# A change to a kernel

A Trainium2 kernel in Tile for eight cores. Each change is traced through the code before it is run; then its result is given, and at the end why.

## The inputs

From the reference program:

~~~python
kernel_name = 'mk_adaln_ffn_d1_seqx_r4_b1276e'
~~~

The reference program's inputs, by name, type and shape, before any split over the cores:

~~~text
x: bfloat16 [4, 512, 512]
fside_BxSxS_0: bfloat16 [4, 512, 512]
cond_512: bfloat16 [4, 128]
L0_cond_w: bfloat16 [512]
L0_cond_u: bfloat16 [512]
L0_ffn_gate_w: bfloat16 [32, 512]
L0_ffn_bias_corr: bfloat16 [32]
L0_ffn_up_w: bfloat16 [32, 256, 512]
L0_ffn_down_w: bfloat16 [32, 512, 256]
L0_ffn_shared_up_w: bfloat16 [1024, 512]
L0_ffn_shared_down_w: bfloat16 [512, 1024]
~~~

## The kernel

This version passes the check below.

~~~python
import numpy as np
from concourse import mybir
import concourse.bass as bass
from concourse.libnrt import ArmIdentity, get_dma_mask_from_physical
A = mybir.AluOpType
AF = mybir.ActivationFunctionType
BF = mybir.dt.bfloat16
F16 = mybir.dt.float16
F32 = mybir.dt.float32
I32 = mybir.dt.int32
ALL = [list(range(8))]
CORES = ("core_a", "core_b", "hbm")
LN_FLOOR = float(np.log(1e-8))
NT = 2048
DUMP = NT + 1
def input_shard_spec():
    return {
        "x": (("core_a", "core_b"), "hbm", None),
        "fside_BxSxS_0": (("core_a", "core_b"), None, None),
        "cond_512": (("core_a", "core_b"), None),
        "L0_ffn_up_w": (CORES, None, None),
        "L0_ffn_down_w": (CORES, None, None),
    }
def _consts():
    p = np.arange(128)
    ident = np.eye(128)
    notlater = -(p[:, None] >= p[None, :]).astype(np.float64)
    cb = np.concatenate([ident, notlater, np.ones((128, 128))], 1)
    hi = np.arange(32).repeat(4)[None].repeat(128, 0)
    lo = np.arange(8).repeat(4)[None].repeat(128, 0)
    tok = (np.arange(16)[None, :, None] * 128 + p[:, None, None] + 1).repeat(4, 2).reshape(128, 64)
    sel = np.zeros((128, 4, 128))
    for g in range(4):
        sel[p, g, g * 32 + p // 4] = 1
    blk = np.zeros((128, 16, 4))
    blk[p, :, p % 4] = 1
    ch = np.concatenate([hi, lo, sel.reshape(128, 512), blk.reshape(128, 64), tok], 1)
    tiny = -(np.arange(32) + 1) * 1e-30
    reset = np.ones((4, 16))
    reset[:, 0] = 0
    dump = DUMP + p[:, None] + 128 * (np.arange(8) // 4)[None, :]
    cf = np.concatenate([tiny[None].repeat(128, 0), reset.reshape(1, 64).repeat(128, 0), dump], 1)
    half = np.zeros((2, 128, 258))
    half[0, :, :256] = np.arange(256)
    half[1, :, :256] = 255 - np.arange(256)
    half[1, :, 256] = 1
    half[0, :, 257] = 1
    return cb, ch, cf, half
def kernel(tc, ins, outs):
    nc = tc.nc
    out = outs[0]
    pa_of = {arm.logical: arm.pa for arm in (ArmIdentity(k, n=128) for k in range(128))}
    ins = {k: v[tuple(slice(None) for _ in v.shape)] for k, v in ins.items()}
    cb_np, ch_np, cf_np, half_np = _consts()
    cb_d = nc.inline_tensor(cb_np.astype(mybir.dt.np(BF)), name="cb")
    ch_d = nc.inline_tensor(ch_np.astype(np.float16), name="ch")
    cf_d = nc.inline_tensor(cf_np.astype(np.float32), name="cf")
    half_d = nc.inline_tensor(half_np.astype(mybir.dt.np(BF)), name="halfc")
    x, fs, cond = ins["x"], ins["fside_BxSxS_0"], ins["cond_512"]
    w_i, u_i = ins["L0_cond_w"], ins["L0_cond_u"]
    gate, bias = ins["L0_ffn_gate_w"], ins["L0_ffn_bias_corr"]
    up_w, dn_w = ins["L0_ffn_up_w"], ins["L0_ffn_down_w"]
    sup, sdn = ins["L0_ffn_shared_up_w"], ins["L0_ffn_shared_down_w"]
    PE, ACT, DVE, POOL = (
        mybir.EngineType.PE, mybir.EngineType.Activation, mybir.EngineType.DVE, mybir.EngineType.Pool,
    )
    with (
        tc.sbuf_pool(name="sb", bufs=1) as sb,
        tc.psum_pool(name="ps", bufs=1) as ps,
        tc.tile_pool(name="dr", bufs=1, space=bass.MemoryType.DRAM) as dr,
        tc.manual_schedule(engines={PE, ACT, DVE, POOL, mybir.EngineType.SP}),
    ):
        nc.scalar.preload_act_table_set("natural_log_exp_and_others")
        pid = nc.sync.partition_id()
        hsel = nc.sync.snap(pid % 2)
        fo = sb.tile([128, 2, 512], BF, name="fo")
        fm = sb.tile([128, 2, 512], BF, name="fm")
        xs = sb.tile([128, 2, 512], BF, name="xs")
        hc = sb.tile([128, 258], BF, name="hc")
        flag = sb.tile([128, 2], F32, name="flag")
        cb = sb.tile([128, 384], BF, name="cb_s")
        ch = sb.tile([128, 736], F16, name="ch_s")
        val = sb.tile([128, 2, 64], F16, name="val")
        cf = sb.tile([128, 104], F32, name="cf_s")
        cond_b = sb.tile([128, 128], BF, name="cond_b")
        wu = sb.tile([8, 128], BF, name="wu")
        gw = sb.tile([32, 512], BF, name="gw")
        bias_b = sb.tile([128, 32], BF, name="bias_b")
        nc.scalar.dma_start(out=cond_b[:], in_=cond.to_broadcast([128, 128]))
        nc.scalar.dma_start(out=wu[0:4, :], in_=w_i.rearrange("(c p) -> c p", p=128))
        nc.scalar.dma_start(out=cb[:], in_=cb_d[:, :])
        nc.sync.dma_start(
            out=fo[:], in_=fs[0, bass.ds((1 - hsel) * 256, 256), :].rearrange("(a p) d -> p a d", p=128)
        )
        nc.sync.dma_start(out=hc[:], in_=half_d[bass.ds(hsel, 1), :, :].rearrange("o p f -> (o p) f"))
        nc.sync.dma_start(
            out=fm[:], in_=fs[0, bass.ds(hsel * 256, 256), :].rearrange("(a p) d -> p a d", p=128)
        )
        nc.sync.dma_start(out=xs[:], in_=x[0].rearrange("(a p) d -> p a d", p=128))
        nc.gpsimd.dma_start(out=wu[4:8, :], in_=u_i.rearrange("(c p) -> c p", p=128))
        nc.sync.dma_start(out=gw[:], in_=gate[:, :])
        nc.sync.dma_start(out=bias_b[:], in_=bias.unsqueeze(0).to_broadcast([128, 32]))
        ident, nlater, ones_b = cb[:, 0:128], cb[:, 128:256], cb[:, 256:384]
        sup_n = sb.tile([128, 8, 512], BF, name="sup_n")
        sdn_n = sb.tile([128, 4, 1024], BF, name="sdn_n")
        up_n = [sb.tile([128, 2, 512], BF, name=f"up_n{e}") for e in range(4)]
        dn_n = [sb.tile([128, 4, 256], BF, name=f"dn_n{e}") for e in range(4)]
        nc.sync.dma_start(out=sup_n[:], in_=sup[:, :].rearrange("(a p) d -> p a d", p=128))
        for e in range(4):
            nc.sync.dma_start(out=up_n[e][:], in_=up_w[e].rearrange("(a p) d -> p a d", p=128))
            nc.sync.dma_start(out=dn_n[e][:], in_=dn_w[e].rearrange("(a p) d -> p a d", p=128))
        nc.sync.dma_start(out=cf[:], in_=cf_d[:, :])
        nc.sync.dma_start(out=ch[:], in_=ch_d[:, 0:736])
        nc.sync.dma_start(out=val[:, 0, :], in_=ch_d[:, 736:800])
        yd = dr.tile([NT + 1 + 256, 512], BF, name="yd")
        parts = [dr.tile([NT + 1 + 256, 512], BF, name=f"part{g}") for g in range(2)]
        zer = sb.tile([128, 2, 512], BF, name="zer")
        wrm = sb.tile([128, 256], BF, name="wrm")
        nc.vector.memset(wrm[:], 0.0)
        w_ps = ps.tile([128, 256], F32, name="w_ps", tag="tr", bufs=2)
        for q in range(12):
            nc.tensor.matmul(w_ps[:], lhsT=wrm[:, 0:128], rhs=wrm[:], start=True, stop=True)
        nc.gpsimd.memset(zer[:], 0.0)
        nc.sync.dma_start(out=yd[DUMP : DUMP + 256, :].rearrange("(a p) d -> p a d", p=128), in_=zer[:])
        def clear(eng, g, q):
            r0 = 1 + 256 * q
            eng.dma_start(out=parts[g][r0 : r0 + 256, :].rearrange("(a p) d -> p a d", p=128), in_=zer[:])
        nc.sync.dma_start(out=sdn_n[:], in_=sdn[:, :].rearrange("(a p) d -> p a d", p=128))
        for q in range(7):
            clear(nc.sync, 0, q)
        s0 = sb.tile([128, 4], F32, name="s0")
        tfv = sb.tile([128, 1], F32, name="tfv")
        mixv = sb.tile([128, 2], F32, name="mixv")
        lmix = sb.tile([128, 2], F32, name="lmix")
        ewc = sb.tile([128, 4], F32, name="ewc")
        ucol = sb.tile([128, 4], F32, name="ucol")
        c30 = sb.tile([128, 1], F32, name="c30")
        nc.vector.memset(c30[:], 30.0)
        lndc = sb.tile([128, 4], F32, name="lndc")
        dcol = sb.tile([128, 4], F32, name="dcol")
        nc.vector.reduce_sum(out=s0[:, 0:1], in_=cond_b[:], axis=mybir.AxisListType.X)
        nc.vector.tensor_scalar(out=s0[:, 1:2], in0=s0[:, 0:1], scalar1=-1.0, scalar2=80.0, op0=A.mult, op1=A.min)
        nc.scalar.activation(s0[:, 2:3], s0[:, 1:2], AF.Exp)
        wu_ps = ps.tile([128, 8], BF, name="wu_ps", tag="sm")
        nc.tensor.transpose(wu_ps[:], wu[:], ident[0:8, 0:8])
        nc.scalar.activation(ewc[:], wu_ps[:, 0:4], AF.Exp)
        for q in range(4):
            nc.tensor.matmul(w_ps[:], lhsT=wrm[:, 0:128], rhs=wrm[:], start=True, stop=True)
        nc.vector.tensor_scalar(out=s0[:, 3:4], in0=s0[:, 2:3], scalar1=1.0, scalar2=None, op0=A.add)
        nc.vector.reciprocal(tfv[:], s0[:, 3:4])
        nc.vector.tensor_scalar(out=mixv[:, 0:1], in0=tfv[:], scalar1=0.5, scalar2=0.5, op0=A.mult, op1=A.add)
        nc.vector.tensor_scalar(out=mixv[:, 1:2], in0=tfv[:], scalar1=0.2, scalar2=0.8, op0=A.mult, op1=A.add)
        nc.scalar.activation(lmix[:], mixv[:], AF.Ln)
        nc.vector.tensor_scalar(out=ucol[:], in0=wu_ps[:, 4:8], scalar1=-1.0, scalar2=30.0, op0=A.mult, op1=A.add)
        nc.vector.tensor_scalar(out=lndc[:], in0=ewc[:], scalar1=-1.0, scalar2=lmix[:, 0:1], op0=A.mult, op1=A.add)
        nc.vector.tensor_scalar(out=lndc[:], in0=lndc[:], scalar1=-1e4, scalar2=None, op0=A.max)
        nc.scalar.activation(dcol[:], lndc[:], AF.Exp)
        jl = sb.tile([128, 4, 256], F32, name="jl")
        def d_jl(c, eng):
            eng.tensor_scalar(out=jl[:, c, :], in0=hc[:, 0:256], scalar1=lndc[:, c : c + 1], scalar2=None, op0=A.mult)
        nc.vector.tensor_copy(out=flag[:], in_=hc[:, 256:258])
        d_jl(0, nc.vector)
        fill = [w_ps]
        def keep_warm(n):
            for q in range(n):
                nc.tensor.matmul(fill[0][:], lhsT=wrm[:, 0:128], rhs=wrm[:], start=True, stop=True)
        idf = sb.tile([128, 128], F32, name="idf")
        ko_ps = ps.tile([128, 4, 256], BF, name="ko_ps", tag="tr", bufs=2)
        km_ps = ps.tile([128, 4, 256], BF, name="km_ps", tag="st", bufs=3)
        k_ps = ps.tile([128, 4, 256], BF, name="k_ps", tag="st", bufs=3)
        x_ps = ps.tile([128, 4, 256], BF, name="x_ps", tag="st", bufs=3)
        kmn = sb.tile([128, 2, 512], BF, name="kmn")
        xcl = sb.tile([128, 2, 512], BF, name="xcl")
        def flip(dst, src):
            for c in range(4):
                for a in range(2):
                    nc.tensor.transpose(
                        dst[:, c, a * 128 : a * 128 + 128], src[:, a, c * 128 : c * 128 + 128], ident
                    )
        flip(ko_ps, fo)
        arg = sb.tile([128, 4, 256], F32, name="arg")
        pw = sb.tile([128, 4, 256], F32, name="pw")
        car = sb.tile([128, 4, 2], F32, name="car")
        carF = sb.tile([128, 4, 2], F32, name="carF")
        fb = sb.tile([128, 2, 4, 2, 256], F32, name="fb", tag="b16b")
        fw, bw = fb[:, 0], fb[:, 1]
        so = sb.tile([128, 2, 4, 2, 256], F32, name="so", tag="b16c")
        src, own = so[:, 0], so[:, 1]
        work = sb.tile([128, 2, 4, 256], F32, name="work")
        lsg, eu = work[:, 0], work[:, 1]
        zz = sb.tile([128, 4, 256], F32, name="zz")
        y32 = sb.tile([128, 4, 256], F32, name="y32")
        y16 = sb.tile([128, 4, 256], BF, name="y16")
        kc = sb.tile([128, 4, 256], BF, name="kc")
        gT = sb.tile([128, 4, 32], F32, name="gT")
        def d_arg(c):
            nc.vector.scalar_tensor_tensor(arg[:, c, :], ko_ps[:, c, :], 30.0, jl[:, c, :], A.min, A.add)
            nc.scalar.activation(pw[:, c, :], arg[:, c, :], AF.Exp, accum_out=car[:, c, 1:2])
        def d_car(c0, n=2):
            for c in range(c0, c0 + n):
                nc.vector.scalar_tensor_tensor(
                    arg[:, c, :], pw[:, c, :], 1.0, ko_ps[:, c, :], A.mult, A.mult, accum_out=car[:, c, 0:1]
                )
            cs = slice(c0, c0 + n)
            nc.vector.tensor_scalar(out=carF[:, cs], in0=car[:, cs], scalar1=flag[:, 0:1], scalar2=None, op0=A.mult)
            nc.vector.scalar_tensor_tensor(
                bw[:, cs, :, 255], car[:, cs], flag[:, 1:2], dcol[:, cs].unsqueeze(2).to_broadcast([128, n, 2]),
                A.mult, A.mult,
            )
        def a_src(c0, n=2):
            cs = slice(c0, c0 + n)
            nc.scalar.activation(src[:, cs, 1, :], km_ps[:, cs, :], AF.Exp)
        def a_kc(c0):
            nc.scalar.copy(kc[:, c0 : c0 + 2, :], k_ps[:, c0 : c0 + 2, :])
        def a_eu(c):
            nc.scalar.activation(eu[:, c, :], k_ps[:, c, :], AF.Relu, scale=-1.0, bias=ucol[:, c : c + 1])
            nc.scalar.activation(eu[:, c, :], eu[:, c, :], AF.Exp, scale=-1.0, bias=c30[:])
        def a_lsg(c0):
            cs = slice(c0, c0 + 2)
            nc.scalar.activation(lsg[:, cs], x_ps[:, cs], AF.Exp, scale=-1.0)
            nc.scalar.activation(lsg[:, cs], lsg[:, cs], AF.Ln, bias=1.0)
        def p_src(c):
            nc.gpsimd.tensor_tensor(out=src[:, c, 0, :], in0=src[:, c, 1, :], in1=kc[:, c, :], op=A.mult)
        def p_own(c):
            nc.gpsimd.tensor_tensor(out=own[:, c, 0, :], in0=eu[:, c, :], in1=kc[:, c, :], op=A.mult)
        def p_add(c, n):
            other = eu[:, c, :] if n else own[:, c, 0, :]
            nc.gpsimd.tensor_tensor(out=own[:, c, n, :], in0=other, in1=fw[:, c, n, :], op=A.add)
        def scan_f(c, n):
            nc.vector.tensor_tensor_scan(
                fw[:, c, n, :], dcol[:, c : c + 1].to_broadcast([128, 256]), src[:, c, n, :], carF[:, c, n : n + 1],
                A.mult, A.add,
            )
        def scan_b(c, n):
            nc.vector.tensor_tensor_scan(
                bw[:, c, n, 254::-1], src[:, c, n, 255:0:-1], dcol[:, c : c + 1].to_broadcast([128, 255]),
                bw[:, c, n, 255:256], A.add, A.mult,
            )
        sums = {}
        def add_up(c, n):
            t = ps.tile([128, 256], F32, name=f"sum{n}", tag=f"acc{n}")
            sums[c, n] = t
            terms = (own, bw)
            for q, term in enumerate(terms):
                nc.tensor.matmul(t[:], lhsT=idf[:], rhs=term[:, c, n, :], start=(q == 0), stop=(q == len(terms) - 1))
        lg_ps = ps.tile([128, 2, 32], F32, name="lg_ps", tag="sm")
        yst = {}
        def d_zz(c):
            nc.vector.scalar_tensor_tensor(zz[:, c, :], arg[:, c, :], LN_FLOOR, lsg[:, c, :], A.max, A.add)
            nc.scalar.activation(zz[:, c, :], zz[:, c, :], AF.Exp, scale=-1.0, bias=lmix[:, 1:2])
        def d_y(c, total=None):
            total = sums[c, 0][:] if total is None else total
            nc.vector.tensor_tensor(out=y32[:, c, :], in0=total, in1=zz[:, c, :], op=A.mult)
            for a in range(2):
                nc.tensor.matmul(
                    lg_ps[:, a, :], lhsT=y32[:, c, a * 128 : a * 128 + 128], rhs=gT[:, c, :],
                    start=(c == 0 and a == 0), stop=(c == 3 and a == 1), skip_group_check=True,
                )
            nc.scalar.copy(y16[:, c, :], y32[:, c, :])
        def y_flip(c):
            if c == 0:
                yst[0] = ps.tile([128, 2, 512], BF, name="y_ps", tag="st", bufs=3)
            for a in range(2):
                nc.tensor.transpose(
                    yst[0][:, a, c * 128 : c * 128 + 128], y16[:, c, a * 128 : a * 128 + 128], ident
                )
        supT = sb.tile([128, 4, 1024], BF, name="supT")
        sdnT = sb.tile([128, 8, 512], BF, name="sdnT")
        upT = [sb.tile([128, 4, 256], BF, name=f"upT{e}") for e in range(4)]
        dnT = [sb.tile([128, 2, 512], BF, name=f"dnT{e}") for e in range(4)]
        def evict(eng, dst, tp):
            if eng is nc.scalar:
                nc.scalar.copy(dst, tp)
            else:
                nc.vector.tensor_copy(out=dst, in_=tp)
        def w_sup(c):
            tp = ps.tile([128, 1024], BF, name="tp", tag="tr", bufs=2)
            for q in range(8):
                nc.tensor.transpose(tp[:, q * 128 : q * 128 + 128], sup_n[:, q, c * 128 : c * 128 + 128], ident)
            return tp
        def w_sup_out(c, tp, eng=nc.scalar):
            evict(eng, supT[:, c, :], tp[:])
        def w_sdn(q2, eng=nc.scalar):
            tp = ps.tile([128, 2, 512], BF, name="tp", tag="tr", bufs=2)
            for q in range(2):
                for c in range(4):
                    hq = 2 * q2 + q
                    nc.tensor.transpose(
                        tp[:, q, c * 128 : c * 128 + 128], sdn_n[:, c, hq * 128 : hq * 128 + 128], ident
                    )
            evict(eng, sdnT[:, 2 * q2 : 2 * q2 + 2, :], tp[:])
        def w_up(e, eng=nc.scalar):
            tp = ps.tile([128, 4, 256], BF, name="tp", tag="tr", bufs=2)
            for c in range(4):
                for h in range(2):
                    nc.tensor.transpose(
                        tp[:, c, h * 128 : h * 128 + 128], up_n[e][:, h, c * 128 : c * 128 + 128], ident
                    )
            evict(eng, upT[e][:], tp[:])
        def w_dn(e, eng=nc.scalar):
            tp = ps.tile([128, 2, 512], BF, name="tp", tag="tr", bufs=2)
            for h in range(2):
                for c in range(4):
                    nc.tensor.transpose(
                        tp[:, h, c * 128 : c * 128 + 128], dn_n[e][:, c, h * 128 : h * 128 + 128], ident
                    )
            evict(eng, dnT[e][:], tp[:])
        keep_warm(3)
        d_arg(0)
        nc.vector.tensor_scalar(out=kmn[:], in0=fm[:], scalar1=30.0, scalar2=None, op0=A.min)
        flip(km_ps, kmn)
        d_jl(1, nc.vector)
        d_arg(1)
        flip(k_ps, fm)
        nc.gpsimd.tensor_copy(out=idf[:], in_=ident)
        d_jl(2, nc.gpsimd)
        d_jl(3, nc.gpsimd)
        d_car(0, 1)
        a_src(0, 1)
        a_kc(0)
        a_src(1, 1)
        a_eu(0)
        a_eu(1)
        p_src(0)
        p_own(0)
        scan_f(0, 1)
        p_add(0, 1)
        p_src(1)
        nc.vector.tensor_scalar(out=xcl[:], in0=xs[:], scalar1=-80.0, scalar2=None, op0=A.max)
        keep_warm(6)
        flip(x_ps, xcl)
        keep_warm(8)
        g_ps = ps.tile([128, 4, 32], BF, name="g_ps", tag="tr", bufs=2)
        for c in range(4):
            nc.tensor.transpose(g_ps[:, c, :], gw[:, c * 128 : c * 128 + 128], ident[0:32, 0:32])
        scan_b(0, 1)
        d_car(1, 1)
        d_arg(2)
        d_arg(3)
        add_up(0, 1)
        a_lsg(0)
        nc.scalar.copy(gT[:], g_ps[:])
        a_src(2)
        scan_f(0, 0)
        p_add(0, 0)
        p_own(1)
        scan_b(0, 0)
        add_up(0, 0)
        nc.scalar.activation(arg[:, 0, :], sums[0, 1][:], AF.Ln)
        a_kc(2)
        a_eu(2)
        d_car(2)
        fill[0] = ps.tile([128, 256], F32, name="f_ps", tag="tr", bufs=2)
        keep_warm(4)
        tps = {}
        for c in range(1, 4):
            scan_f(c, 1)
            p_add(c, 1)
            if c == 1:
                p_src(2)
            scan_b(c, 1)
            d_zz(c - 1)
            if c == 1:
                a_eu(3)
                a_lsg(2)
            add_up(c, 1)
            if c > 1:
                tps[c - 2] = w_sup(c - 2)
                y_flip(c - 2)
                w_sup_out(c - 2, tps[c - 2])
            scan_f(c, 0)
            if c < 3:
                p_add(c, 0)
                p_own(c + 1)
            if c < 2:
                p_src(c + 2)
            nc.scalar.activation(arg[:, c, :], sums[c, 1][:], AF.Ln)
            if c < 3:
                keep_warm(2)
            d_y(c - 1)
            scan_b(c, 0)
            if c < 3:
                add_up(c, 0)
        nc.vector.tensor_tensor(out=own[:, 3, 0, :], in0=own[:, 3, 0, :], in1=fw[:, 3, 0, :], op=A.add)
        d_zz(3)
        y_flip(2)
        tps[2] = w_sup(2)
        nc.vector.tensor_tensor(out=own[:, 3, 0, :], in0=own[:, 3, 0, :], in1=bw[:, 3, 0, :], op=A.add)
        keep_warm(2)
        d_y(3, own[:, 3, 0, :])
        w_sup_out(2, tps[2])
        y_flip(3)
        ysend = sb.tile([128, 2, 512], BF, name="ysend")
        ydv = yd[1 : NT + 1, :].rearrange("(r a p) d -> p r a d", r=8, a=2)
        wall = sb.tile([128, 8, 2, 4], F32, name="wall")
        wsend = sb.tile([128, 8, 2, 4], F32, name="wsend")
        r1 = sb.tile([128, 2, 32], F32, name="r1")
        sc = sb.tile([128, 2, 32], F32, name="sc")
        scc = sb.tile([128, 2, 8, 4], F32, name="scc")
        nc.vector.tensor_scalar(out=r1[:], in0=lg_ps[:], scalar1=-1.0, scalar2=80.0, op0=A.mult, op1=A.min)
        nc.vector.tensor_copy(out=ysend[:, 0, :], in_=yst[0][:, 0, :])
        nc.scalar.activation(r1[:], r1[:], AF.Exp)
        nc.scalar.activation(r1[:], r1[:], AF.Ln, bias=1.0)
        nc.scalar.activation(sc[:], r1[:], AF.Exp, scale=-1.0)
        nc.scalar.copy(ysend[:, 1, :], yst[0][:, 1, :])
        nc.vector.tensor_tensor(
            out=scc[:].rearrange("p a g q -> p a (g q)"), in0=sc[:],
            in1=bias_b[:].unsqueeze(1).to_broadcast([128, 2, 32]), op=A.add,
        )
        hi = sb.tile([128, 16, 2], F32, name="hi")
        pr = sb.tile([128, 16, 2], F32, name="pr")
        g1 = sb.tile([128, 16], F32, name="g1")
        g2 = sb.tile([128, 16], F32, name="g2")
        gs = sb.tile([128, 2, 8], F32, name="gs")
        sv = scc[:].rearrange("p a g (h z) -> p (a g) h z", z=2)
        nc.vector.tensor_tensor(out=hi[:], in0=sv[:, :, :, 0], in1=sv[:, :, :, 1], op=A.max)
        nc.vector.tensor_tensor(out=pr[:], in0=sv[:, :, :, 0], in1=sv[:, :, :, 1], op=A.add)
        nc.vector.tensor_tensor(out=g1[:], in0=hi[:, :, 0], in1=hi[:, :, 1], op=A.add)
        nc.vector.tensor_tensor(out=g2[:], in0=pr[:, :, 0], in1=pr[:, :, 1], op=A.max)
        nc.vector.tensor_tensor(out=gs[:].rearrange("p a g -> p (a g)"), in0=g1[:], in1=g2[:], op=A.max)
        mx = sb.tile([128, 2, 8], F32, name="mx")
        gm = sb.tile([128, 2, 8], F32, name="gm")
        mk = sb.tile([128, 2, 32], F32, name="mk")
        for a in range(2):
            nc.vector.max(mx[:, a, :], gs[:, a, :])
        nc.vector.tensor_tensor(out=gm[:], in0=gs[:], in1=mx[:, :, 3:4].to_broadcast([128, 2, 8]), op=A.is_ge)
        nc.vector.tensor_tensor(
            out=mk[:].rearrange("p a (g q) -> p (a g) q", q=4), in0=scc[:].rearrange("p a g q -> p (a g) q"),
            in1=gm[:].rearrange("p a g -> p (a g)").unsqueeze(2).to_broadcast([128, 16, 4]), op=A.mult,
        )
        nc.vector.tensor_tensor(
            out=mk[:], in0=mk[:], in1=cf[:, 0:32].unsqueeze(1).to_broadcast([128, 2, 32]), op=A.add
        )
        mx2 = sb.tile([128, 2, 8], F32, name="mx2")
        wt = sb.tile([128, 2, 32], F32, name="wt")
        wsum = sb.tile([128, 2], F32, name="wsum")
        for a in range(2):
            nc.vector.max(mx2[:, a, :], mk[:, a, :])
        for a in range(2):
            nc.vector.scalar_tensor_tensor(
                wt[:, a, :], mk[:, a, :], mx2[:, a, 3:4], sc[:, a, :], A.is_ge, A.mult, accum_out=wsum[:, a : a + 1]
            )
        nc.vector.tensor_scalar(out=wsum[:], in0=wsum[:], scalar1=1e-20, scalar2=None, op0=A.add)
        nc.vector.reciprocal(wsum[:], wsum[:])
        for a in range(2):
            nc.vector.tensor_scalar(
                out=wsend[:, :, a, :], in0=wt[:, a, :].rearrange("p (s e) -> p s e", e=4),
                scalar1=wsum[:, a : a + 1], scalar2=2.5, op0=A.mult, op1=A.mult,
            )
        hsh = sb.tile([128, 8, 256], BF, name="hsh")
        def s_up(q2):
            h_ps = ps.tile([128, 2, 256], F32, name="h_ps", tag="st", bufs=3)
            for q in range(2):
                hq = 2 * q2 + q
                for c in range(4):
                    nc.tensor.matmul(
                        h_ps[:, q, :], lhsT=supT[:, c, hq * 128 : hq * 128 + 128], rhs=y16[:, c, :],
                        start=(c == 0), stop=(c == 3),
                    )
            hr = sb.tile([128, 2, 256], BF, name="hr", bufs=2)
            nc.scalar.activation(hr[:], h_ps[:], AF.Relu)
            nc.gpsimd.tensor_tensor(out=hsh[:, 2 * q2 : 2 * q2 + 2, :], in0=hr[:], in1=hr[:], op=A.mult)
        ccx = tc.collective(replica_groups=ALL, shared_outs=[yd[:], wall[:]], sems=2)
        with ccx as cc:
            incy = 0
            incy += cc.remote_dma_broadcast_einops(
                ydv[:, :, 0, :], ysend[:, 0, :], remote_sem=cc.sems[0], repeat="R p d -> S p R d"
            )
            w_sup_out(3, w_sup(3))
            w_up(0)
            s_up(0)
            incw = cc.remote_dma_broadcast_einops(
                wall[:].rearrange("p r a e -> p r (a e)"), wsend[:].rearrange("p s a e -> p s (a e)"),
                remote_sem=cc.sems[1], rearrange="R p S f -> S p R f",
            )
            incy += cc.remote_dma_broadcast_einops(
                ydv[:, :, 1, :], ysend[:, 1, :], remote_sem=cc.sems[0], repeat="R p d -> S p R d"
            )
            cc.wait_inc(cc.sems[1], incw, acquire=[wall[:]])
            cc.wait_inc(cc.sems[0], incy, acquire=[yd[:]])
        w_dn(0)
        s_up(1)
        w_up(1, nc.vector)
        s_up(2)
        w_dn(1)
        wv = wall[:].rearrange("p r a e -> p (r a) e")
        wT = wall[:].rearrange("p r a e -> p e (r a)")
        mb = sb.tile([128, 4, 16], BF, name="mb")
        pb = sb.tile([128, 4, 16], BF, name="pb")
        un = sb.tile([128, 4, 16], F32, name="un")
        nc.vector.tensor_scalar(out=mb[:], in0=wT, scalar1=0.0, scalar2=None, op0=A.is_gt)
        nc.vector.tensor_tensor_scan(
            pb[:].rearrange("p e i -> p (e i)"), cf[:, 32:96], mb[:].rearrange("p e i -> p (e i)"), 0.0, A.mult, A.add
        )
        nc.scalar.copy(val[:, 1, :], wv.rearrange("p i e -> p (i e)"))
        nc.vector.tensor_scalar(out=un[:], in0=wT, scalar1=0.0, scalar2=1024.0, op0=A.is_le, op1=A.mult)
        pos_ps = ps.tile([128, 4, 16], F32, name="pos_ps", tag="sm")
        nc.tensor.matmul(pos_ps[:], lhsT=nlater, rhs=mb[:], start=True, stop=False)
        nc.tensor.matmul(pos_ps[:], lhsT=ones_b, rhs=pb[:], start=False, stop=True)
        nc.vector.memset(zer[:, 0, 0:2], 0.0)
        clear(nc.scalar, 0, 7)
        clear(nc.scalar, 0, 8)
        s_up(3)
        clear(nc.scalar, 1, 0)
        w_up(2)
        clear(nc.scalar, 1, 1)
        w_dn(2)
        clear(nc.scalar, 1, 2)
        clear(nc.scalar, 1, 3)
        posi = sb.tile([128, 16, 4], I32, name="posi")
        ab = sb.tile([128, 2, 64], I32, name="ab")
        ah = sb.tile([128, 2, 64], F16, name="ah")
        nc.vector.tensor_tensor(out=posi[:].rearrange("p i e -> p e i"), in0=pos_ps[:], in1=un[:], op=A.add)
        pf = posi[:].rearrange("p i e -> p (i e)")
        nc.vector.tensor_scalar(out=ab[:, 1, :], in0=pf, scalar1=7, scalar2=None, op0=A.bitwise_and)
        nc.vector.tensor_scalar(out=ab[:, 0, :], in0=pf, scalar1=3, scalar2=None, op0=A.arith_shift_right)
        nc.vector.tensor_copy(out=ah[:], in_=ab[:])
        oa = sb.tile([128, 16, 32, 4], F16, name="oa")
        ob = sb.tile([128, 16, 8, 4], F16, name="ob")
        rb = sb.tile([128, 2, 16, 8, 4], F16, name="rb")
        nc.vector.tensor_tensor(
            out=ob[:], in0=ah[:, 1, :].rearrange("p (i e) -> p i e", e=4).unsqueeze(2).to_broadcast([128, 16, 8, 4]),
            in1=ch[:, 128:160].rearrange("p (b e) -> p b e", e=4).unsqueeze(1).to_broadcast([128, 16, 8, 4]),
            op=A.is_equal,
        )
        def one_hot_a(i0, n):
            nc.vector.tensor_tensor(
                out=oa[:, i0 : i0 + n],
                in0=ah[:, 0, 4 * i0 : 4 * (i0 + n)].rearrange("p (i e) -> p i e", e=4).unsqueeze(2).to_broadcast([128, n, 32, 4]),
                in1=ch[:, 0:128].rearrange("p (a e) -> p a e", e=4).unsqueeze(1).to_broadcast([128, n, 32, 4]),
                op=A.is_equal,
            )
        def weigh(s, eng):
            eng.tensor_tensor(
                out=rb[:, s], in0=ob[:],
                in1=val[:, s, :].rearrange("p (i e) -> p i e", e=4).unsqueeze(2).to_broadcast([128, 16, 8, 4]),
                op=A.mult,
            )
        tm = sb.tile([128, 2, 2, 4, 4], F16, name="tm")
        def compact(s):
            t_ps = ps.tile([128, 32], F32, name="t_ps", tag=("sm", "acc0")[s])
            for i in range(16):
                nc.tensor.matmul(
                    t_ps[:], lhsT=oa[:, i].rearrange("p a e -> p (a e)"), rhs=rb[:, s, i].rearrange("p b e -> p (b e)"),
                    start=(i == 0), stop=(i == 15),
                )
            nc.vector.tensor_tensor(
                out=tm[:, s].rearrange("p h l e -> p (h l e)"), in0=t_ps[:], in1=ch[:, 672:704], op=A.mult
            )
            i_ps = ps.tile([128, 8], F32, name="i_ps", tag=("sm", "acc0")[s])
            for g in range(4):
                nc.tensor.matmul(
                    i_ps[:], lhsT=ch[:, 160 + 128 * g : 288 + 128 * g],
                    rhs=tm[:, s, :, g, :], start=(g == 0), stop=(g == 3),
                )
            return i_ps
        weigh(0, nc.vector)
        weigh(1, nc.gpsimd)
        one_hot_a(0, 8)
        one_hot_a(8, 8)
        i_ps = compact(0)
        emp = sb.tile([128, 8], F32, name="emp")
        idx = sb.tile([128, 8], I32, name="idx")
        wsl = sb.tile([128, 8], F32, name="wsl")
        nc.vector.scalar_tensor_tensor(emp[:], i_ps[:], 0.0, cf[:, 96:104], A.is_equal, A.mult)
        nc.vector.tensor_tensor(out=idx[:], in0=i_ps[:], in1=emp[:], op=A.add)
        nc.vector.tensor_copy(out=wsl[:], in_=compact(1)[:])
        w_up(3)
        clear(nc.scalar, 1, 4)
        clear(nc.scalar, 1, 5)
        w_dn(3, nc.vector)
        w_sdn(0)
        clear(nc.scalar, 1, 6)
        clear(nc.scalar, 1, 7)
        w_sdn(1, nc.vector)
        clear(nc.scalar, 1, 8)
        acc = {}
        def s_down(a, hqs):
            if a not in acc:
                acc[a] = ps.tile([128, 512], F32, name=f"acc{a}", tag=f"acc{a}")
            for hq in hqs:
                nc.tensor.matmul(
                    acc[a][:], lhsT=hsh[:, hq, a * 128 : a * 128 + 128], rhs=sdnT[:, hq, :],
                    start=(hq == 0), stop=False,
                )
            if 7 in hqs:
                nc.tensor.matmul(acc[a][:], lhsT=ident, rhs=xs[:, a, :], start=False, stop=True)
        xe, xeT, he = {}, {}, {}
        SYNC = mybir.DependencyInfo(mybir.DependencyClass.Sync, mybir.DependencyReason.DATA)
        def gather(j):
            xe[j] = sb.tile([128, 512], BF, name="xe", bufs=8)
            nc.gpsimd.indirect_dma_start(
                out=xe[j][:], out_offset=None, in_=yd[:],
                in_offset=bass.IndirectOffsetOnAxis(ap=idx[:, j : j + 1], axis=0),
            )
        def e_flip(j):
            xt_ps = ps.tile([128, 4, 128], BF, name="xt_ps", tag="tr", bufs=2)
            xeT[j] = sb.tile([128, 4, 128], BF, name="xeT", bufs=3)
            for c in range(4):
                nc.tensor.transpose(xt_ps[:, c, :], xe[j][:, c * 128 : c * 128 + 128], ident)
            nc.vector.tensor_copy(out=xeT[j][:], in_=xt_ps[:])
        def e_up(j):
            e = j % 4
            he[j] = sb.tile([128, 2, 128], BF, name="he", bufs=3)
            hr = sb.tile([128, 2, 128], BF, name="hr2", bufs=2)
            h_ps = ps.tile([128, 2, 128], F32, name="h_ps", tag="st", bufs=3)
            for q in range(2):
                for c in range(4):
                    nc.tensor.matmul(
                        h_ps[:, q, :], lhsT=upT[e][:, c, q * 128 : q * 128 + 128], rhs=xeT[j][:, c, :],
                        start=(q == 0 and c == 0), stop=(q == 1 and c == 3), skip_group_check=True,
                    )
            nc.scalar.activation(hr[:], h_ps[:], AF.Relu)
            nc.vector.tensor_tensor(out=he[j][:], in0=hr[:], in1=hr[:], op=A.mult)
        sc_in = {}
        def e_down(j):
            o_ps = ps.tile([128, 512], F32, name="o_ps", tag="st", bufs=3)
            for q in range(2):
                nc.tensor.matmul(
                    o_ps[:], lhsT=he[j][:, q, :], rhs=dnT[j % 4][:, q, :], start=(q == 0), stop=(q == 1)
                )
            sc_in[j] = sb.tile([128, 512], BF, name="ye", bufs=8)
            nc.scalar.activation(sc_in[j][:], o_ps[:], AF.Copy, scale=wsl[:, j : j + 1])
        prev = [[], []]
        def scatter(e, h):
            g = e % 2
            it = nc.gpsimd.indirect_dma_start(
                out=parts[g][:], out_offset=bass.IndirectOffsetOnAxis(ap=idx[:, e + 4 * h : e + 4 * h + 1], axis=0),
                in_=sc_in[e + 4 * h][:], in_offset=None, compute_op=A.add,
            ).ins
            if h:
                tc.declare_no_dep(it, halves[0], reason="disjoint rows")
                halves.append(it)
            else:
                halves[:] = [it]
            for before in prev[g]:
                tc.add_manual_dep(it, before.name, SYNC, reason="sums of two experts")
            if h:
                prev[g] = list(halves)
        halves = []
        seq = (0, 4, 1, 5, 2, 6, 3, 7)
        for j in seq[:6]:
            gather(j)
        rcv = [sb.tile([128, 2, 2, 8, 256], BF, name=f"rcv{g}", tag=("b16b", "b16c")[g]) for g in range(2)]
        pv = [t[1 : NT + 1, :].rearrange("(s a p) (z d) -> a z p s d", s=8, a=2, z=2) for t in parts]
        fin = sb.tile([128, 2, 2, 256], BF, name="fin")
        allf = sb.tile([128, 2, 2, 8, 256], BF, name="allf")
        ov = out.rearrange("b (h a p) (z d) -> a z p (b h) d", h=2, a=2, z=2)
        pieces = [(a, z) for z in range(2) for a in range(2)]
        def send_back(cc, g):
            for n, (a, z) in enumerate(pieces):
                inc = cc.remote_dma_broadcast_einops(
                    rcv[g][:, a, z], pv[g][a, z], remote_sem=cc.sems[4 * g + n], rearrange="R p S d -> S p R d"
                )
                for before in prev[g]:
                    tc.add_manual_dep(cc.last_trigger.ins, before.name, SYNC, reason="last sums")
                cc.wait_inc(cc.sems[4 * g + n], inc, acquire=[rcv[g][:, a, z]])
        def add_back(g, a, z):
            for r in range(8):
                nc.tensor.matmul(
                    acc[a][:, z * 256 : z * 256 + 256], lhsT=ident, rhs=rcv[g][:, a, z, r, :], start=False,
                    stop=(r == 7), skip_group_check=True,
                )
        e_flip(seq[0])
        e_flip(seq[1])
        e_up(seq[0])
        e_up(seq[1])
        e_down(seq[0])
        e_flip(seq[2])
        e_down(seq[1])
        scatter(0, 0)
        scatter(0, 1)
        gather(3)
        gather(7)
        e_flip(seq[3])
        e_up(seq[2])
        for n in range(3, 8):
            if n + 1 < 8:
                e_flip(seq[n + 1])
            e_up(seq[n])
            e_down(seq[n - 1])
            if n == 4:
                scatter(1, 0)
                scatter(1, 1)
            elif n == 6:
                scatter(2, 0)
                scatter(2, 1)
            if n == 6:
                w_sdn(2)
        e_down(seq[7])
        w_sdn(3, nc.vector)
        s_down(0, range(8))
        s_down(1, range(8))
        with tc.collective(replica_groups=ALL, shared_outs=[rcv[0][:], rcv[1][:], allf[:]], shared_ins=[], sems=12) as cc:
            scatter(3, 0)
            send_back(cc, 0)
            scatter(3, 1)
            send_back(cc, 1)
            fill[0] = ps.tile([128, 256], F32, name="f2_ps", tag="tr", bufs=2)
            for a, z in pieces:
                keep_warm(3)
                add_back(0, a, z)
            keep_warm(6)
            for n, (a, z) in enumerate(pieces):
                add_back(1, a, z)
                if a == 0:
                    nc.scalar.copy(fin[:, a, z, :], acc[a][:, z * 256 : z * 256 + 256])
                else:
                    nc.vector.tensor_copy(out=fin[:, a, z, :], in_=acc[a][:, z * 256 : z * 256 + 256])
                for arm in tc.SwitchCoreId([POOL], n=128):
                    rank = arm.logical % 8
                    first = pa_of[arm.logical - rank]
                    mask = get_dma_mask_from_physical(arm.pa.phys, first.phys)
                    if rank:
                        cc.remote_dma(
                            allf[:, a, z, rank, :], fin[:, a, z, :], remote_sem=cc.sems[8 + n], pid=first.pnc,
                            routing_id=first.rid, dma_engine_mask=mask,
                        )
            for arm in tc.SwitchCoreId([POOL, mybir.EngineType.SP], n=128):
                rank = arm.logical % 8
                first = pa_of[arm.logical - rank]
                if rank == 0:
                    chip = [pa_of[arm.logical + r].phys for r in range(1, 8)]
                    inc = sum(get_dma_mask_from_physical(q, first.phys).bit_count() for q in chip)
                    for n, (a, z) in enumerate(pieces):
                        nc.sync.dma_start(out=ov[a, z][:, 0], in_=fin[:, a, z, :])
                        cc.wait_inc(cc.sems[8 + n], inc, acquire=[allf[:, a, z]])
                        nc.sync.dma_start(out=ov[a, z][:, 1:8], in_=allf[:, a, z, 1:8])
~~~

## The check

Each version is built for the chip and then run in the instruction-level simulator with its race detector on. The run must end, and the outputs must be finite and agree with the reference within bounds. A version can fail by a data race, a semaphore race, a deadlock, NaN or inf, wrong values, a read of memory that it has not written, or a refusal by the build. The simulator fills memory that was never written with NaN and refuses most reads of bytes that still belong to an earlier tile. Tile gives a tile its slot at its first write; tiles of one tag take their slots in the order in which the code first writes them, while other ready work may be reordered; a deadlock over slots is found when the kernel is built.

## Change 1, to the kernel above

~~~diff
--- before.py
+++ after.py
@@ -113,7 +113,7 @@
         nc.sync.dma_start(out=ch[:], in_=ch_d[:, 0:736])
         nc.sync.dma_start(out=val[:, 0, :], in_=ch_d[:, 736:800])
         yd = dr.tile([NT + 1 + 256, 512], BF, name="yd")
-        parts = [dr.tile([NT + 1 + 256, 512], BF, name=f"part{g}") for g in range(2)]
+        part = dr.tile([NT + 1 + 256, 512], BF, name="part")
         zer = sb.tile([128, 2, 512], BF, name="zer")
         wrm = sb.tile([128, 256], BF, name="wrm")
         nc.vector.memset(wrm[:], 0.0)
@@ -122,12 +122,12 @@
             nc.tensor.matmul(w_ps[:], lhsT=wrm[:, 0:128], rhs=wrm[:], start=True, stop=True)
         nc.gpsimd.memset(zer[:], 0.0)
         nc.sync.dma_start(out=yd[DUMP : DUMP + 256, :].rearrange("(a p) d -> p a d", p=128), in_=zer[:])
-        def clear(eng, g, q):
+        def clear(q):
             r0 = 1 + 256 * q
-            eng.dma_start(out=parts[g][r0 : r0 + 256, :].rearrange("(a p) d -> p a d", p=128), in_=zer[:])
+            nc.sync.dma_start(out=part[r0 : r0 + 256, :].rearrange("(a p) d -> p a d", p=128), in_=zer[:])
         nc.sync.dma_start(out=sdn_n[:], in_=sdn[:, :].rearrange("(a p) d -> p a d", p=128))
         for q in range(7):
-            clear(nc.sync, 0, q)
+            clear(q)
         s0 = sb.tile([128, 4], F32, name="s0")
         tfv = sb.tile([128, 1], F32, name="tfv")
         mixv = sb.tile([128, 2], F32, name="mixv")
@@ -196,11 +196,14 @@
         def d_arg(c):
             nc.vector.scalar_tensor_tensor(arg[:, c, :], ko_ps[:, c, :], 30.0, jl[:, c, :], A.min, A.add)
             nc.scalar.activation(pw[:, c, :], arg[:, c, :], AF.Exp, accum_out=car[:, c, 1:2])
-        def d_car(c0, n=2):
-            for c in range(c0, c0 + n):
-                nc.vector.scalar_tensor_tensor(
-                    arg[:, c, :], pw[:, c, :], 1.0, ko_ps[:, c, :], A.mult, A.mult, accum_out=car[:, c, 0:1]
-                )
+        def d_car_sum(c):
+            nc.vector.scalar_tensor_tensor(
+                arg[:, c, :], pw[:, c, :], 1.0, ko_ps[:, c, :], A.mult, A.mult, accum_out=car[:, c, 0:1]
+            )
+        def d_car(c0, n=2, summed=False):
+            if not summed:
+                for c in range(c0, c0 + n):
+                    d_car_sum(c)
             cs = slice(c0, c0 + n)
             nc.vector.tensor_scalar(out=carF[:, cs], in0=car[:, cs], scalar1=flag[:, 0:1], scalar2=None, op0=A.mult)
             nc.vector.scalar_tensor_tensor(
@@ -334,8 +337,9 @@
         for c in range(4):
             nc.tensor.transpose(g_ps[:, c, :], gw[:, c * 128 : c * 128 + 128], ident[0:32, 0:32])
         scan_b(0, 1)
-        d_car(1, 1)
+        d_car_sum(1)
         d_arg(2)
+        d_car(1, 1, True)
         d_arg(3)
         add_up(0, 1)
         a_lsg(0)
@@ -367,7 +371,6 @@
             if c > 1:
                 tps[c - 2] = w_sup(c - 2)
                 y_flip(c - 2)
-                w_sup_out(c - 2, tps[c - 2])
             scan_f(c, 0)
             if c < 3:
                 p_add(c, 0)
@@ -378,17 +381,19 @@
             if c < 3:
                 keep_warm(2)
             d_y(c - 1)
+            if c == 2:
+                w_sup_out(0, tps[0])
             scan_b(c, 0)
             if c < 3:
                 add_up(c, 0)
         nc.vector.tensor_tensor(out=own[:, 3, 0, :], in0=own[:, 3, 0, :], in1=fw[:, 3, 0, :], op=A.add)
         d_zz(3)
+        w_sup_out(1, tps[1])
         y_flip(2)
         tps[2] = w_sup(2)
         nc.vector.tensor_tensor(out=own[:, 3, 0, :], in0=own[:, 3, 0, :], in1=bw[:, 3, 0, :], op=A.add)
         keep_warm(2)
         d_y(3, own[:, 3, 0, :])
-        w_sup_out(2, tps[2])
         y_flip(3)
         ysend = sb.tile([128, 2, 512], BF, name="ysend")
         ydv = yd[1 : NT + 1, :].rearrange("(r a p) d -> p r a d", r=8, a=2)
@@ -466,6 +471,7 @@
             incy += cc.remote_dma_broadcast_einops(
                 ydv[:, :, 0, :], ysend[:, 0, :], remote_sem=cc.sems[0], repeat="R p d -> S p R d"
             )
+            w_sup_out(2, tps[2])
             w_sup_out(3, w_sup(3))
             w_up(0)
             s_up(0)
@@ -480,7 +486,7 @@
             cc.wait_inc(cc.sems[0], incy, acquire=[yd[:]])
         w_dn(0)
         s_up(1)
-        w_up(1, nc.vector)
+        w_up(1)
         s_up(2)
         w_dn(1)
         wv = wall[:].rearrange("p r a e -> p (r a) e")
@@ -498,15 +504,11 @@
         nc.tensor.matmul(pos_ps[:], lhsT=nlater, rhs=mb[:], start=True, stop=False)
         nc.tensor.matmul(pos_ps[:], lhsT=ones_b, rhs=pb[:], start=False, stop=True)
         nc.vector.memset(zer[:, 0, 0:2], 0.0)
-        clear(nc.scalar, 0, 7)
-        clear(nc.scalar, 0, 8)
+        clear(7)
+        clear(8)
         s_up(3)
-        clear(nc.scalar, 1, 0)
         w_up(2)
-        clear(nc.scalar, 1, 1)
         w_dn(2)
-        clear(nc.scalar, 1, 2)
-        clear(nc.scalar, 1, 3)
         posi = sb.tile([128, 16, 4], I32, name="posi")
         ab = sb.tile([128, 2, 64], I32, name="ab")
         ah = sb.tile([128, 2, 64], F16, name="ah")
@@ -566,14 +568,9 @@
         nc.vector.tensor_tensor(out=idx[:], in0=i_ps[:], in1=emp[:], op=A.add)
         nc.vector.tensor_copy(out=wsl[:], in_=compact(1)[:])
         w_up(3)
-        clear(nc.scalar, 1, 4)
-        clear(nc.scalar, 1, 5)
         w_dn(3, nc.vector)
         w_sdn(0)
-        clear(nc.scalar, 1, 6)
-        clear(nc.scalar, 1, 7)
         w_sdn(1, nc.vector)
-        clear(nc.scalar, 1, 8)
         acc = {}
         def s_down(a, hqs):
             if a not in acc:
@@ -621,46 +618,29 @@
                 )
             sc_in[j] = sb.tile([128, 512], BF, name="ye", bufs=8)
             nc.scalar.activation(sc_in[j][:], o_ps[:], AF.Copy, scale=wsl[:, j : j + 1])
-        prev = [[], []]
-        def scatter(e, h):
-            g = e % 2
-            it = nc.gpsimd.indirect_dma_start(
-                out=parts[g][:], out_offset=bass.IndirectOffsetOnAxis(ap=idx[:, e + 4 * h : e + 4 * h + 1], axis=0),
-                in_=sc_in[e + 4 * h][:], in_offset=None, compute_op=A.add,
-            ).ins
-            if h:
-                tc.declare_no_dep(it, halves[0], reason="disjoint rows")
-                halves.append(it)
-            else:
-                halves[:] = [it]
-            for before in prev[g]:
-                tc.add_manual_dep(it, before.name, SYNC, reason="sums of two experts")
-            if h:
-                prev[g] = list(halves)
-        halves = []
+        prev = []
+        def scatter(e):
+            insts = []
+            for j in (e, e + 4):
+                it = nc.gpsimd.indirect_dma_start(
+                    out=part[:], out_offset=bass.IndirectOffsetOnAxis(ap=idx[:, j : j + 1], axis=0),
+                    in_=sc_in[j][:], in_offset=None, compute_op=A.add,
+                )
+                insts.append(it.ins)
+            tc.declare_no_dep(insts[1], insts[0], reason="disjoint rows")
+            for it in insts:
+                for before in prev:
+                    tc.add_manual_dep(it, before.name, SYNC, reason="sums of two experts")
+            prev[:] = insts
         seq = (0, 4, 1, 5, 2, 6, 3, 7)
         for j in seq[:6]:
             gather(j)
-        rcv = [sb.tile([128, 2, 2, 8, 256], BF, name=f"rcv{g}", tag=("b16b", "b16c")[g]) for g in range(2)]
-        pv = [t[1 : NT + 1, :].rearrange("(s a p) (z d) -> a z p s d", s=8, a=2, z=2) for t in parts]
+        rcv = sb.tile([128, 2, 2, 8, 256], BF, name="rcv", tag="b16b")
+        pv = part[1 : NT + 1, :].rearrange("(s a p) (z d) -> a z p s d", s=8, a=2, z=2)
         fin = sb.tile([128, 2, 2, 256], BF, name="fin")
         allf = sb.tile([128, 2, 2, 8, 256], BF, name="allf")
         ov = out.rearrange("b (h a p) (z d) -> a z p (b h) d", h=2, a=2, z=2)
         pieces = [(a, z) for z in range(2) for a in range(2)]
-        def send_back(cc, g):
-            for n, (a, z) in enumerate(pieces):
-                inc = cc.remote_dma_broadcast_einops(
-                    rcv[g][:, a, z], pv[g][a, z], remote_sem=cc.sems[4 * g + n], rearrange="R p S d -> S p R d"
-                )
-                for before in prev[g]:
-                    tc.add_manual_dep(cc.last_trigger.ins, before.name, SYNC, reason="last sums")
-                cc.wait_inc(cc.sems[4 * g + n], inc, acquire=[rcv[g][:, a, z]])
-        def add_back(g, a, z):
-            for r in range(8):
-                nc.tensor.matmul(
-                    acc[a][:, z * 256 : z * 256 + 256], lhsT=ident, rhs=rcv[g][:, a, z, r, :], start=False,
-                    stop=(r == 7), skip_group_check=True,
-                )
         e_flip(seq[0])
         e_flip(seq[1])
         e_up(seq[0])
@@ -668,8 +648,7 @@
         e_down(seq[0])
         e_flip(seq[2])
         e_down(seq[1])
-        scatter(0, 0)
-        scatter(0, 1)
+        scatter(0)
         gather(3)
         gather(7)
         e_flip(seq[3])
@@ -679,30 +658,31 @@
                 e_flip(seq[n + 1])
             e_up(seq[n])
             e_down(seq[n - 1])
-            if n == 4:
-                scatter(1, 0)
-                scatter(1, 1)
-            elif n == 6:
-                scatter(2, 0)
-                scatter(2, 1)
-            if n == 6:
+            if n in (4, 6):
+                scatter(n // 2 - 1)
+            if n == 7:
                 w_sdn(2)
         e_down(seq[7])
+        scatter(3)
         w_sdn(3, nc.vector)
         s_down(0, range(8))
         s_down(1, range(8))
-        with tc.collective(replica_groups=ALL, shared_outs=[rcv[0][:], rcv[1][:], allf[:]], shared_ins=[], sems=12) as cc:
-            scatter(3, 0)
-            send_back(cc, 0)
-            scatter(3, 1)
-            send_back(cc, 1)
-            fill[0] = ps.tile([128, 256], F32, name="f2_ps", tag="tr", bufs=2)
-            for a, z in pieces:
-                keep_warm(3)
-                add_back(0, a, z)
-            keep_warm(6)
+        fill[0] = ps.tile([128, 256], F32, name="f2_ps", tag="tr", bufs=2)
+        keep_warm(14)
+        with tc.collective(replica_groups=ALL, shared_outs=[rcv[:], allf[:]], shared_ins=[], sems=8) as cc:
             for n, (a, z) in enumerate(pieces):
-                add_back(1, a, z)
+                inc = cc.remote_dma_broadcast_einops(
+                    rcv[:, a, z], pv[a, z], remote_sem=cc.sems[n], rearrange="R p S d -> S p R d"
+                )
+                for before in prev:
+                    tc.add_manual_dep(cc.last_trigger.ins, before.name, SYNC, reason="last sums")
+                cc.wait_inc(cc.sems[n], inc, acquire=[rcv[:, a, z]])
+            for n, (a, z) in enumerate(pieces):
+                for r in range(8):
+                    nc.tensor.matmul(
+                        acc[a][:, z * 256 : z * 256 + 256], lhsT=ident, rhs=rcv[:, a, z, r, :], start=False,
+                        stop=(r == 7), skip_group_check=True,
+                    )
                 if a == 0:
                     nc.scalar.copy(fin[:, a, z, :], acc[a][:, z * 256 : z * 256 + 256])
                 else:
@@ -713,7 +693,7 @@
                     mask = get_dma_mask_from_physical(arm.pa.phys, first.phys)
                     if rank:
                         cc.remote_dma(
-                            allf[:, a, z, rank, :], fin[:, a, z, :], remote_sem=cc.sems[8 + n], pid=first.pnc,
+                            allf[:, a, z, rank, :], fin[:, a, z, :], remote_sem=cc.sems[4 + n], pid=first.pnc,
                             routing_id=first.rid, dma_engine_mask=mask,
                         )
             for arm in tc.SwitchCoreId([POOL, mybir.EngineType.SP], n=128):
@@ -724,5 +704,5 @@
                     inc = sum(get_dma_mask_from_physical(q, first.phys).bit_count() for q in chip)
                     for n, (a, z) in enumerate(pieces):
                         nc.sync.dma_start(out=ov[a, z][:, 0], in_=fin[:, a, z, :])
-                        cc.wait_inc(cc.sems[8 + n], inc, acquire=[allf[:, a, z]])
+                        cc.wait_inc(cc.sems[4 + n], inc, acquire=[allf[:, a, z]])
                         nc.sync.dma_start(out=ov[a, z][:, 1:8], in_=allf[:, a, z, 1:8])
~~~

### Trace

Step 1. Hunks in order.
- `parts` (two DRAM tiles) becomes one `part`, [2305, 512] BF.
- `clear(q)` always issues from `nc.sync`, and its first loop is q = 0..6.
- `d_car` is split: `d_car_sum(c)` writes `arg[:, c]` and `car[:, c, 0:1]`, and `summed=True` skips that part.
- The order becomes `d_car_sum(1)`, `d_arg(2)`, `d_car(1, 1, True)`, `d_arg(3)`.
- The `w_sup_out` evictions move: 0 after `d_y(1)`, 1 after `d_zz(3)`, 2 into the first collective. They touch tag "tr", bufs=2.
- `w_up(1)` evicts on ACT instead of DVE.
- `clear(7)` and `clear(8)` go on SP, and nine clears of the second tile are gone.
- `scatter(e)` issues both halves into `part`, with `prev` as one flat list.
- `rcv` is one tile under "b16b"; the "b16c" alias is gone. `send_back` and `add_back` are inlined for one set.
- `w_sdn(2)` moves from n == 6 to n == 7, and `scatter(3)` goes before the collective.
- `f2_ps` moves before the collective with `keep_warm(14)`. The semaphores become 8, indices n and 4 + n.

Step 2. Are any old names left? `clear(1, 0)` to `clear(1, 8)` are all removed in the three later hunks, and every remaining call has one argument. `parts`, `halves`, `send_back` and `add_back` have no use left. `SYNC`, `pieces` and `prev` are defined before use. Nothing is left dangling.

Step 3. Does every byte of `part` that is read have a writer? `r0 = 1 + 256 * q` gives rows 1..256 for q=0, 1537..1792 for q=6, 1793..2048 for q=7 and 2049..2304 for q=8. The tile ends at row 2305 exclusive. Row 0 stays unwritten, but `pv` starts at row 1 and stops before 2049. Real scatter indices are token numbers 1..2048. Empty slots get `DUMP + p + 128 * (j // 4)`, which is 2049..2304. The accumulate therefore reads only cleared rows.

Step 4. Are the late clears ordered? `nc.vector.memset(zer[:, 0, 0:2], 0.0)` writes bytes that clears 0..6 read and clears 7 and 8 read afterwards. `zer` is one tracked tile, so Tile supplies both edges. The printed SP instructions before `clear(7)` are loads and earlier clears, none needing later DVE work. The scatter's out is `part[:]`, which overlaps all nine clears in DRAM, so its write is tracked after them.

Step 5. Can two accumulates race now that four experts share one tile? `scatter(0)` issues j=0 and 4 with `prev` empty. `scatter(1)` issues j=1 and 5, each with a Sync edge to both 0 and 4; then 2 and 6 wait on 1 and 5, and 3 and 7 on 2 and 6. The skill's DMA page warns that an accumulate loses a write landing between its read and its write, so completion waits are what matter, and these are Sync edges. The only undone order is `tc.declare_no_dep(insts[1], insts[0], ...)`. The halves of one expert hold different slots and therefore different tokens, and their dump rows differ by 128. The indices within one half are distinct as well.

Step 6. Is each `sc_in` written before its scatter? The order is seq = 0,4,1,5,2,6,3,7. `scatter(0)` follows `e_down` of 0 and 4. At n=4, `e_down(seq[3])` is 5 and `scatter(4 // 2 - 1)` is scatter(1), needing 1 and 5. At n=6, `e_down(seq[5])` is 6 and scatter(2) needs 2 and 6. `scatter(3)` follows `e_down(seq[7])`, which is 7, while 3 was done at n=7. All eight "ye" slots are distinct.

Step 7. Does the `d_car` split break a value? `d_car_sum(1)` reads `pw[:, 1]` and `ko_ps`, and writes `arg[:, 1]` and `car[:, 1, 0]`. `d_arg(2)` touches index 2 only. `d_car(1, 1, True)` then writes `carF[:, 1]` and `bw[:, 1, :, 255]`. `arg[:, 1]` is replaced by the Ln in the same trip, before `d_zz(1)`. `d_car(2)` still sums 2 and 3 itself.

Step 8. Can the "tr" slots lock up with the delayed evictions? Before the loop, `g_ps` takes the slot of `w_ps`, whose last use is the `keep_warm(8)` ahead of it. `g_ps` is copied to `gT`, and `ko_ps` is last read in `d_car(2)`, so `f_ps` gets one slot and the other comes free. `f_ps` lives until the `keep_warm(2)` after `w_sup(2)`.
At c=2, `w_sup(0)` takes the free slot B. ACT evicts it after the `y16` copy of `d_y(1)`, which needs `y32[1]` from DVE and `sums[1, 0]`, accumulated at c=1.
At c=3, `w_sup(1)` waits for that eviction, already earlier in ACT's order. ACT evicts tps[1] after the Exp of `d_zz(3)`, which needs `sums[3, 1]`, written on PE ahead of `w_sup(1)`.
Then `w_sup(2)` waits on that eviction. Is anything ACT needs before it queued on PE behind `w_sup(2)`? `d_y(3)` comes later on both engines, so no cycle forms.

Step 9. What of tps[2], held until the collective? PE's next "tr" user is `w_sup(3)`, which takes the slot of `f_ps`, free after the last warm matmul. ACT before `w_sup_out(2, tps[2])` runs the r1 and sc activations and the `ysend` copy, which need `lg_ps` and `yst`; PE writes both before `w_sup(3)`. `w_up(0)` then needs tps[2]'s slot, evicted ahead of it. Two live tiles fit in two slots.

Step 10. Does `w_up(1)` on ACT stall in a loop? ACT then runs the `s_up(1)` Relu, `upT[1]`, the `s_up(2)` Relu and `dnT[1]`. The `hr` slot for `s_up(2)` is freed by Pool's square of `s_up(0)`, which is written before the `wait_inc` calls. The sends need `ysend` and `wsend`, made earlier by ACT and DVE. No cycle.

Step 11. `w_sdn(2)` at n == 7 comes before `s_down`, which reads `sdnT`. `f2_ps` takes a "tr" slot after the evictions are queued; its fourteen matmuls use `start=True` and nobody reads it.

Step 12. Is `rcv` free when peers write it? It holds 2·2·8·256·2 = 16384 bytes, equal to `fb`. The last `fw` and `bw` reads are index 3's adds and scans, long before. `shared_outs=[rcv[:], allf[:]]` lists it for the handshake; that handshake's internals are not printed. Every piece has `acquire=[rcv[:, a, z]]` before its matmuls.

Step 13. Do the semaphores collide? Indices 0..3 serve the `rcv` pieces and 4..7 the `allf` pieces, out of `sems=8`. Both the sender and the final wait use `4 + n`. Each is one wait for one full sum.

Step 14. Does the send read `part` too soon? Each trigger has Sync edges to both instructions in `prev`, which are j=3 and 7; the earlier scatters follow by the chain in step 5.

Step 15. Are the sums right? `s_down` opens acc0 and acc1 with `start` at hq=0, then adds `xs`. The eight matmuls per piece use `start=False`; by the skill's PSUM page the set bits make them add. ACT reads acc0's z=0 half while PE later writes z=1 in the same bank, a collision case on that page, and Tile serializes same-bank pairs of two engines within a tensor. One BF sum of up to four experts replaces two sums of up to two, which costs at most a little more rounding on small terms.

Step 16. No fault was found. The riskiest new access is the accumulate of all four experts into one `part`, closed by `tc.add_manual_dep(it, before.name, SYNC, ...)` over both halves of `prev`. The next riskiest is the late eviction of tps[1] and tps[2], closed by the slot walk in steps 8 and 9. The forecast is a pass, with some doubt left for the unseen collective internals.

Verdict before the run: it passes the check (chance of passing: 88 in 100).

### Result

The version passed the check.

## Why change 1 passed

A near version deadlocked:

~~~text
concourse.bass_interp.DeadlockException: Deadlock detected!
Tile tp_450 (needed by I-451, InstMatmult from kernel.py::282) is waiting for a slot of tag 'tr' of pool 'ps' (bufs=2); all of that tag's slots are held by f_ps_351, tp_427.
If the tiles on a line above must be live at the same time, raise bufs= for their tag or give some of them another tag.
Core 0, ins I-452, InstMatmult from kernel.py::282 deadlocked waiting for instruction I-451, InstMatmult from kernel.py::282 to start in instruction I-452
Core 0, ins I-453, InstMatmult from kernel.py::282 deadlocked waiting for instruction I-452, InstMatmult from kernel.py::282 to start in instruction I-453
[cut]
~~~

From that version to this one:

~~~diff
--- before.py
+++ after.py
@@ -389,4 +389,5 @@
         nc.vector.tensor_tensor(out=own[:, 3, 0, :], in0=own[:, 3, 0, :], in1=fw[:, 3, 0, :], op=A.add)
         d_zz(3)
+        w_sup_out(1, tps[1])
         y_flip(2)
         tps[2] = w_sup(2)
@@ -471,5 +472,4 @@
                 ydv[:, :, 0, :], ysend[:, 0, :], remote_sem=cc.sems[0], repeat="R p d -> S p R d"
             )
-            w_sup_out(1, tps[1])
             w_sup_out(2, tps[2])
             w_sup_out(3, w_sup(3))
~~~

It holds because `w_sup_out(1, tps[1])` stands right after `d_zz(3)`, ahead of `tps[2] = w_sup(2)`. Tag "tr" has `bufs=2`. In that stretch `f_ps` holds one slot until the `keep_warm(2)` after `w_sup(2)`, so the `tp` tiles share the other.

In the near version that eviction stood inside the first collective. Its message says tp_450 waits for a slot while `f_ps_351, tp_427` hold both. Line 282 is the transpose in `w_sup`, and only the place of `w_sup_out(1, tps[1])` differs, so these are `tps[2]` waiting behind `tps[1]`. Neither holder could leave. The last matmuls on `f_ps` stand behind `w_sup(2)` on PE, as do the `d_y(3)` matmuls that complete `lg_ps`. ACT reached the old eviction only after the `r1` and `sc` activations, which need `lg_ps`. I-452 waiting for I-451 to start shows PE's order.

In this version ACT evicts `tps[1]` after the Exp of `d_zz(3)`, which needs `sums[3, 1]`, written on PE before `w_sup(1)`. Nothing it needs lies behind `w_sup(2)`. `tps[2]` may wait for the collective because `w_sup(3)` takes the slot `f_ps` has left.

The deciding rule, that when all of a tag's slots are held a tile gets one only when a holder's last access is done, comes from the code's `bufs=2` and the message.

The trace in hindsight. The forecast was right, and step 8 decided it: it set the eviction of `tps[1]` before `w_sup(2)` and asked what ACT needs from behind it on PE. Step 9 closed the wait of `tps[2]`.

Step 2 is false in "all removed in the three later hunks": two hunks remove them, four clears (0 to 3) in one and five (4 to 8) in the other. Step 4 is false in "are loads and earlier clears": the SP queue also carries the store of `zer` into `yd[DUMP : DUMP + 256, :]`. That store needs no later DVE work, so its conclusion stands.

Step 12 rested on the collective's unprinted handshake. The pass shows no race reported there in the simulator; it settles nothing about the chip.

To carry over. When an eviction of a two-slot PSUM tag is delayed, list which tiles hold the slots at the next allocation, and check that the eviction and everything it needs come before that allocation's instructions on their in-order engines.
